# A change to a kernel

A Trainium2 kernel in Tile for eight cores. Each change is traced through the code before it is run; then its result is given, and at the end why.

## The inputs

From the reference program:

~~~python
kernel_name = 'mk_flamingo_gated_d1_seqx_r4_f37d0c'
~~~

The reference program's inputs, by name, type and shape, before any split over the cores:

~~~text
x: bfloat16 [32, 128, 256]
ctx_1024: bfloat16 [32, 128, 256]
g_xattn: bfloat16 [1]
g_ffn: bfloat16 [1]
L0_xattn_w_q: bfloat16 [256, 256]
L0_xattn_b_q: bfloat16 [256]
L0_xattn_w_k: bfloat16 [256, 256]
L0_xattn_b_k: bfloat16 [256]
L0_xattn_w_v: bfloat16 [256, 256]
L0_xattn_b_v: bfloat16 [256]
L0_xattn_w_o: bfloat16 [256, 256]
L0_xattn_b_o: bfloat16 [256]
L0_ffn_W1: bfloat16 [8, 256, 1024]
L0_ffn_b1: bfloat16 [8, 1024]
L0_ffn_W2: bfloat16 [8, 1024, 256]
L0_ffn_b2: bfloat16 [8, 256]
L0_ffn_Wr: bfloat16 [256, 8]
L0_ffn_br: bfloat16 [8]
~~~

## The kernel

This version passes the check below. Parts that the changes do not touch are left out, as marked.

~~~python
import concourse.bass as bass
import concourse.tile as tile
from concourse import mybir
from concourse.masks import make_identity
from concourse.libnrt import CoreAddress, get_dma_mask_from_physical, logical_to_physical_core_id
BF = mybir.dt.bfloat16
# ... lines 7 to 12 stand in the diff
NEG = -1.0e30
def input_shard_spec():
    s8 = ("core_a", "core_b", "hbm")
    return {"x": (s8, None, None), "ctx_1024": (s8, None, None)}
def gather_to_rank0(tc, cc, out, every, ob):
    nc = tc.nc
    out_v = out.rearrange("(r b) s d -> b s r d", b=4)
    for arm in tc.SwitchCoreId([mybir.EngineType.Pool, mybir.EngineType.SP]):
        r = arm.logical % 8
        first = arm.logical - r
        me = int(arm) % 128
        if r:
            to = logical_to_physical_core_id(first, arm.node_id_4)
            addr = CoreAddress.from_physical(to)
            mask = get_dma_mask_from_physical(me, to)
            for b in range(4):
                cc.remote_dma(every[:, b, r], ob[:, b], remote_sem=cc.sems[b], pid=addr.pnc,
                              routing_id=addr.rid, dma_engine_mask=mask)
        else:
            cc.wait_entry_barrier(synchronizes=[])
            inc = sum(bin(get_dma_mask_from_physical(logical_to_physical_core_id(first + p, arm.node_id_4), me)
                          ).count("1") for p in range(1, 8))
            nc.sync.dma_start(out=out_v[0, :, 0], in_=ob[:, 0])
            for b in range(4):
                cc.wait_inc(cc.sems[b], inc, acquire=[every[:, b]])
                if b:
                    nc.sync.dma_start(out=out_v[b, :, 0], in_=ob[:, b])
                nc.sync.dma_start(out=out_v[b, :, 1:8], in_=every[:, b, 1:8])
def kernel(tc, ins, outs):
    nc = tc.nc
    out = outs[0]
    with (
        tc.tile_pool(name="cst", bufs=1) as cst,
        tc.tile_pool(name="big", bufs=1) as big,
        tc.tile_pool(name="wk", bufs=2) as wk,
    ):
        fr_cm = tc.tile_pool(name="fr", bufs=1)
        fr = fr_cm.__enter__()
        ps_cm = tc.tile_pool(name="ps", bufs=1, space=bass.MemoryType.PSUM)
        ps = ps_cm.__enter__()
        ET = mybir.EngineType
        wn = {k: cst.tile([128, 2, 256], BF, name=f"w{k}n") for k in "qkvo"}
        def load_w(eng, k):
            eng.dma_start(out=wn[k][:], in_=ins[f"L0_xattn_w_{k}"].rearrange("(t p) d -> p t d", p=128))
        load_w(nc.scalar, "k")
        xt = fr.tile([128, 4, 256], BF, name="xt")
        nc.sync.dma_start(out=xt[:], in_=ins["x"].rearrange("b s d -> s b d"))
        g0 = cst.tile([128, 2], BF, name="g0")
        nc.gpsimd.dma_start(out=g0[:, 0:1], in_=ins["g_xattn"][:].unsqueeze(0).to_broadcast([128, 1]))
        nc.gpsimd.dma_start(out=g0[:, 1:2], in_=ins["g_ffn"][:].unsqueeze(0).to_broadcast([128, 1]))
        cx = fr.tile([128, 4, 256], BF, name="cx")
        nc.sync.dma_start(out=cx[:], in_=ins["ctx_1024"].rearrange("b s d -> s b d"))
        mh = cst.tile([128, 4], F32, name="mh")
        nc.vector.memset(mh[:], -0.5)
        warm = cst.tile([128, 4], F32, name="warm")
        nc.scalar.activation(warm[:], mh[:], AF.Tanh)
        load_w(nc.scalar, "q")
        load_w(nc.scalar, "v")
        bqk = cst.tile([4, 2, 4, 16], BF, name="bqk")
        for j, k in enumerate("qk"):
            nc.sync.dma_start(out=bqk[:, j], in_=ins[f"L0_xattn_b_{k}"].rearrange("(m i d) -> m i d", m=4, i=4))
        load_w(nc.sync, "o")
        bor = cst.tile([1, 256], BF, name="bor")
        nc.sync.dma_start(out=bor[:], in_=ins["L0_xattn_b_o"][:].unsqueeze(0))
        bvc = cst.tile([128, 2], BF, name="bvc")
        nc.sync.dma_start(out=bvc[:], in_=ins["L0_xattn_b_v"].rearrange("(t p) -> p t", p=128))
        boc = cst.tile([128, 2], BF, name="boc")
        nc.sync.dma_start(out=boc[:], in_=ins["L0_xattn_b_o"].rearrange("(t p) -> p t", p=128))
        brb = cst.tile([128, 8], BF, name="brb")
        nc.sync.dma_start(out=brb[:], in_=ins["L0_ffn_br"][:].unsqueeze(0).to_broadcast([128, 8]))
        wr = cst.tile([128, 2, 8], BF, name="wr")
        nc.sync.dma_start(out=wr[:], in_=ins["L0_ffn_Wr"].rearrange("(t p) e -> p t e", p=128))
        w1 = [big.tile([128, 2, 1024], BF, name=f"w1_{e}") for e in range(8)]
        w2 = [big.tile([128, 8, 256], BF, name=f"w2_{e}") for e in range(8)]
        b1n = cst.tile([64, 128], BF, name="b1n")
        b2n = cst.tile([8, 256], BF, name="b2n")
        for e in range(8):
            nc.sync.dma_start(out=w1[e][:], in_=ins["L0_ffn_W1"][e].rearrange("(t p) h -> p t h", p=128))
            nc.sync.dma_start(out=w2[e][:], in_=ins["L0_ffn_W2"][e].rearrange("(c p) d -> p c d", p=128))
# ... lines 92 to 99 stand in the diff
        wT = {}
        for k in "kq":
            wT[k] = cst.tile([128, 2, 16, 32], BF, name=f"w{k}T")
            nc.vector.memset(wT[k][:], 0.0)
        nc.vector.memset(bpad[:], 0.0)
        nc.vector.memset(bpad[:, 1, :, 16:17], 1.0)
        wT["v"] = cst.tile([128, 2, 256], BF, name="wvT")
        wT["o"] = cst.tile([128, 2, 256], BF, name="woT")
        NM = [fr.tile([128, 4, 4, 32], BF, name=f"NM{b}") for b in range(4)]
        nc.vector.memset(NM[0][:], 0.0)
        nc.vector.memset(NM[1][:], 0.0)
        ones = cst.tile([128, 128], BF, name="ones")
        crow = cst.tile([128, 256], BF, name="crow")
        row0 = cst.tile([128, 128], BF, name="row0")
        msk = big.tile([128, 5, 8], BF, name="msk")
        mk = cst.tile([128, 128], BF, name="mk")
        mk4 = mk[:].unsqueeze(1).to_broadcast([128, 4, 128])
# ... lines 117 to 131 stand in the diff
        QT = fr.tile([128, 4, 512], BF, name="QT")
        KT = fr.tile([128, 4, 512], BF, name="KT")
        qb = cst.tile([128, 2, 4], F32, name="qb")
        xn = fr.tile([128, 4, 256], BF, name="xn")
        x2 = big.tile([128, 4, 256], F32, name="x2")
        x2n = big.tile([128, 4, 256], BF, name="x2n")
        lg = big.tile([128, 4, 8], F32, name="lg")
        mx = big.tile([128, 4, 8], F32, name="mx")
        nws = cst.tile([128, 8], F32, name="nws")
        M = cst.tile([128, 2, 8], BF, name="M")
        wrg = cst.tile([128, 2, 8], BF, name="wrg")
        lgx = cst.tile([128, 4, 8], F32, name="lgx")
        pms = cst.tile([128, 5, 8], F32, name="pms")
        pws = cst.tile([128, 8], F32, name="pws")
        mv2 = cst.tile([128, 4, 2], F32, name="mv2")
        rs2 = cst.tile([128, 4], F32, name="rs2")
        nmr = cst.tile([128, 4], F32, name="nmr")
        mv1 = cst.tile([128, 4, 2], F32, name="mv1")
        rs1 = cst.tile([128, 4], F32, name="rs1")
        PTs = [fr.tile([128, 4, 4, 128], BF, name=f"PT{b}") for b in range(4)]
        def pool_constants():
            nc.gpsimd.memset(mk[:], 0.0)
            nc.gpsimd.affine_select(out=mk[:], in_=mk[:], compare_op=A.is_ge, fill=NEG, base=0,
                                    pattern=[[-1, 128]], channel_multiplier=1)
            for b in range(4):
                nc.gpsimd.memset(Va[b][:, :, 16:17], 1.0)
            nc.gpsimd.memset(ones[:], 1.0)
            nc.gpsimd.memset(crow[:], 0.0)
            nc.gpsimd.memset(row0[:], 0.0)
            nc.gpsimd.memset(row0[0:1], 1.0)
            nc.gpsimd.memset(mkT[:], 0.0)
            nc.gpsimd.affine_select(out=mkT[:], in_=mkT[:], compare_op=A.is_ge, fill=NEG, base=0,
                                    pattern=[[1, 128]], channel_multiplier=-1)
# ... lines 165 to 186 stand in the diff
            nc.vector.tensor_scalar(rs, var, 1e-5, None, A.add)
            nc.gpsimd.tensor_tensor(rs, rs, mh[:, 0:n], A.pow)
        def ln1_stats(h):
            st1 = wk.tile([128, 2, 6], F32, name="st1", tag="st1")
            j0 = 2 * h
            for j in range(2):
                nc.vector.bn_stats(st1[:, j], xt[:, j0 + j])
            for j in range(2):
                nc.vector.bn_aggr(mv1[:, j0 + j], st1[:, j])
            rstd(rs1[:, j0:j0 + 2], mv1[:, j0:j0 + 2, 1], 2)
        def ln1_apply(h):
            for j in (2 * h, 2 * h + 1):
                nc.vector.tensor_scalar(xn[:, j], xt[:, j], mv1[:, j, 0:1], rs1[:, j:j + 1], A.subtract, A.mult)
        def transpose_pair(src_ap, tag="mm"):
            pt = psum([128, 2, 2, 128], BF, "pt", tag)
            for dt in range(2):
                for j in range(2):
                    nc.tensor.transpose(pt[:, dt, j], src_ap[:, j, dt * 128:(dt + 1) * 128], ident[:])
            return pt
        def halves(dst, h):
            return dst[:, :, 256 * h:256 * h + 256].rearrange("p t (j c) -> p t j c", j=2)
        def heads_evict(k, pt):
            nc.scalar.copy(wT[k][:, :, :, 0:16], pt[:].rearrange("p t j (h d) -> p t (j h) d", d=16))
        def project(k, m, src, tag):
            p = psum([128, 512], F32, "p" + k, tag)
            for t in range(2):
                nc.tensor.matmul(p[:], wT[k][:, t, 4 * m:4 * m + 4], src[:, t], start=t == 0, stop=t == 1)
            return p
        sb, tb, pos_, pxs, st = {}, {}, {}, {}, {}
        def S(b, g):
            tok = slice(128 * b, 128 * b + 128)
            t_ = sb[b, g] = [psum([128, 4, 128], F32, "s", "s") for _ in range(2)]
            for ii in range(2):
                nc.tensor.matmul(t_[ii][:], ident[:], mk4, start=True, stop=False)
            for m in range(4):
                for ii in range(2):
                    r = slice(64 * g + 32 * ii, 64 * g + 32 * ii + 32)
                    nc.tensor.matmul(t_[ii][:, m], QT[r, m, tok], KT[r, m, tok], start=False, stop=m == 3)
        def R(b, i):
            nc.vector.tensor_reduce(NM[b][:, :, i, 16:17], sb[b, i // 2][i % 2][:], axis=AX.X, op=A.max,
                                    negate=True)
        def N(b):
            pn = sb[b, "n"] = psum([128, 4, 128], BF, "pn", "mm")
            for m in range(4):
                nc.tensor.transpose(pn[:, m], NM[b][:, m].rearrange("p i d -> p (i d)"), ident[:])
        def Q(b):
            q2 = sb[b, "q"] = wk.tile([128, 4, 128], BF, name="Q2")
            nc.vector.tensor_tensor(q2[:], sb[b, "n"][:], QT[:, :, 128 * b:128 * b + 128], A.add)
        def fill(n):
            for _ in range(n):
                pf = psum([128, 512], F32, "pf", "t")
                nc.tensor.matmul(pf[:], ident[:], mk4, start=True, stop=True)
        def T0(b, g, tag, warm=0):
            t_ = tb[b, g] = [psum([128, 4, 128], F32, "sT", tag) for _ in range(2)]
            for _ in range(warm):
                nc.tensor.matmul(t_[0][:], ident[:], mkT4, start=True, stop=True)
            for ii in range(2):
                nc.tensor.matmul(t_[ii][:], ident[:], mkT4, start=True, stop=False)
        def T(b, g, tag="t"):
            tok = slice(128 * b, 128 * b + 128)
            pre = (b, g) in tb
            t_ = tb[b, g] if pre else [psum([128, 4, 128], F32, "sT", tag) for _ in range(2)]
            tb[b, g] = t_
            for m in range(4):
                for ii in range(2):
                    r = slice(64 * g + 32 * ii, 64 * g + 32 * ii + 32)
                    nc.tensor.matmul(t_[ii][:, m], KT[r, m, tok], sb[b, "q"][r, m], start=not pre,
                                     stop=m == 3 if pre else True)
        def E(b, g):
            for ii in range(2):
                P = PTs[b][:, 2 * g + ii]
                nc.scalar.activation(P, tb[b, g][ii][:], AF.Exp)
                if (b, g) != (3, 1):
                    nc.gpsimd.affine_select(out=P, in_=P, compare_op=A.is_ge, fill=0.0, base=0,
                                            pattern=[[0, 4], [1, 128]], channel_multiplier=-1)
        def V(b):
            po = pos_[b] = psum([128, 16, 17], F32, "po", "mm")
            for i in range(4):
                for m in range(4):
                    nc.tensor.matmul(po[:, 4 * m + i], PTs[b][:, i, m], Va[b][:, 4 * m + i], start=True, stop=True)
        def O(b):
            po = pos_[b]
            ri = wk.tile([128, 16], F32, name="ri")
            nc.vector.reciprocal(ri[:], po[:, :, 16])
            o = st[b, "O"] = wk.tile([128, 16, 16], BF, name="O")
            nc.vector.tensor_tensor(o[:], po[:, :, 0:16], ri[:].unsqueeze(2).to_broadcast([128, 16, 16]), A.mult)
        def P(b, vec=False):
            o = st[b, "O"]
            pt = psum([128, 2, 128], BF, "ptO", "mm")
            for t in range(2):
                nc.tensor.transpose(pt[:, t], o[:, 8 * t:8 * t + 8].rearrange("p h d -> p (h d)"), ident[:])
            OT = st[b, "OT"] = wk.tile([128, 2, 128], BF, name="OT")
            if vec:
                nc.vector.tensor_copy(OT[:], pt[:])
            else:
                nc.scalar.copy(OT[:], pt[:])
        def X0(h):
            px = psum([128, 2, 256], F32, "px", "s")
            nc.tensor.matmul(px[:], ident[:], xt[:, 2 * h:2 * h + 2], start=True, stop=False)
            nc.tensor.matmul(px[:], row0[:], crow[:].unsqueeze(1).to_broadcast([128, 2, 256]), start=False,
                             stop=True)
            for j in range(2):
                st[2 * h + j, "px"] = px[:, j]
        def X(b):
            OT, px = st[b, "OT"], st[b, "px"]
            for t in range(2):
                nc.tensor.matmul(px, OT[:, t], wT["o"][:, t], start=False, stop=t == 1, skip_group_check=True)
            pl = st[b, "pl"] = psum([128, 8], F32, "pl", "mm")
            for t in range(2):
                nc.tensor.matmul(pl[:], OT[:, t], M[:, t], start=t == 0, stop=t == 1)
        def B(b):
            st2 = wk.tile([128, 6], F32, name="st2")
            nc.vector.bn_stats(st2[:], st[b, "px"])
            nc.vector.tensor_tensor(lgx[:, b], lgx[:, b], st[b, "pl"][:], A.add)
            nc.vector.bn_aggr(mv2[:, b], st2[:])
        def C(h):
            r = slice(2 * h, 2 * h + 2)
            rstd(rs2[:, r], mv2[:, r, 1], 2)
            for b in (2 * h, 2 * h + 1):
                nc.vector.scalar_tensor_tensor(lg[:, b], nws[:], mv2[:, b, 0:1], lgx[:, b], A.mult, A.add)
        def D(h):
            r = slice(2 * h, 2 * h + 2)
            two = (2 * h, 2 * h + 1)
            for b in two:
                nc.vector.scalar_tensor_tensor(lg[:, b], lg[:, b], rs2[:, b:b + 1], brb[:], A.mult, A.add)
            for b in two:
                nc.vector.max(mx[:, b], lg[:, b])
            nc.vector.scalar_tensor_tensor(nmr[:, r], mv2[:, r, 0], -1.0, rs2[:, r], A.mult, A.mult)
            nc.vector.tensor_tensor(msk[:, r], lg[:, r], mx[:, r, 1:2].to_broadcast([128, 2, 8]), A.is_ge)
# ... lines 316 to 322 stand in the diff
                pb_ = st["rc"] = psum([128, 512], F32, "prc", "mm")
                pm = pb_[:, 0:64].rearrange("p (a e) -> p a e", e=8)
                for t in range(2):
                    for c in range(2):
                        nc.tensor.matmul(pm[:, t], wn["o"][:, c, 128 * t:128 * t + 128], wr[:, c], start=c == 0,
                                         stop=c == 1)
                for c in range(2):
                    nc.tensor.matmul(pm[:, 2], ones[:], wr[:, c], start=c == 0, stop=c == 1)
                for b in range(4):
                    for c in range(2):
                        nc.tensor.matmul(pm[:, 3 + b], xnT[:, c, 128 * b:128 * b + 128], wr[:, c], start=c == 0,
                                         stop=c == 1)
                for t in range(2):
                    nc.tensor.matmul(pb_[0:1, 256:512], bvc[:, t:t + 1], wT["o"][:, t], start=t == 0, stop=t == 1)
                nc.scalar.mul(M[:], pm[:, 0:2], tg[:, 0:1])
                nc.scalar.copy(pms[:], pm[:, 2:7])
                return
            pb_ = st["rc"]
            pw_ = pb_[:, 64:72]
            for t in range(2):
                nc.tensor.matmul(pw_, bvc[:, t:t + 1].to_broadcast([128, 128]), M[:, t], start=t == 0, stop=False)
            for c in range(2):
                nc.tensor.matmul(pw_, boc[:, c:c + 1].to_broadcast([128, 128]), wrg[:, c], start=False,
                                 stop=c == 1)
        def router_constants3():
            pb_ = st["rc"]
            nc.vector.tensor_copy(pws[:], pb_[:, 64:72])
            nc.vector.scalar_tensor_tensor(crow[0:1], bor[:], tg[0:1, 0:1], pb_[0:1, 256:512], A.mult, A.add)
        def router_constants2():
            nc.vector.tensor_scalar(nws[:], pms[:, 0], -1.0, None, A.mult)
            sd1 = wk.tile([128, 4], F32, name="sd1")
            nc.vector.reciprocal(sd1[:], rs1[:])
            t1 = wk.tile([128, 4, 8], F32, name="t1")
            nc.vector.tensor_tensor(lgx[:], pms[:, 1:5], sd1[:].unsqueeze(2).to_broadcast([128, 4, 8]), A.mult)
            nc.vector.tensor_tensor(t1[:], nws[:].unsqueeze(1).to_broadcast([128, 4, 8]),
                                    mv1[:, :, 0:1].to_broadcast([128, 4, 8]), A.mult)
            nc.vector.tensor_tensor(t1[:], pws[:].unsqueeze(1).to_broadcast([128, 4, 8]), t1[:], A.subtract)
            nc.vector.tensor_tensor(lgx[:], lgx[:], t1[:], A.add)
        with tc.manual_schedule(engines={ET.PE, ET.Activation, ET.DVE}):
            for _ in range(6):
                pw0 = psum([128, 512], F32, "pw0", "t")
                nc.tensor.matmul(pw0[:], wT["k"][:, 0, 0:4], wT["k"][:, 0], start=True, stop=True)
            ln1_stats(0)
            ln1_stats(1)
            heads_evict("k", transpose_pair(wn["k"][:]))
            pool_constants()
            pc = [transpose_pair(cx[:, 2 * h:2 * h + 2]) for h in range(2)]
            nc.scalar.copy(halves(cxT[:], 0), pc[0][:])
            nc.vector.tensor_copy(halves(cxT[:], 1), pc[1][:])
            heads_evict("q", transpose_pair(wn["q"][:], "t"))
            nc.vector.tensor_copy(bpad[:, :, :, 0:16], bqk[:])
            pb0 = psum([128, 2, 4], BF, "pb0", "t")
            for j in range(2):
                nc.tensor.transpose(pb0[:, j], bpad[:, j].rearrange("p i d -> p (i d)"), ident[0:4, 0:4])
            ln1_apply(0)
            nc.vector.tensor_scalar(qb[:, 0], pb0[:, 0], 0.25, None, A.mult)
            nc.vector.tensor_copy(qb[:, 1], pb0[:, 1])
            ln1_apply(1)
            def k_evict(m, p, vec=False):
                if vec:
                    nc.vector.tensor_scalar(KT[:, m], p[:], qb[:, 1, m:m + 1], None, A.add)
                else:
                    nc.scalar.activation(KT[:, m], p[:], AF.Identity, bias=qb[:, 1, m:m + 1])
            def q_evict(m, p, vec):
                if vec:
                    nc.vector.tensor_scalar(QT[:, m], p[:], 0.25, qb[:, 0, m:m + 1], A.mult, A.add)
# ... lines 389 to 402 left out
            def VV(b, tag):
                pv = psum([128, 256], F32, "pv", tag)
# ... lines 405 to 407 left out
                nc.scalar.copy(Va[b][:, :, 0:16], pv[:].rearrange("p (h d) -> p h d", d=16))
            S(0, 0)
            S(0, 1)
            R(0, 0)
            R(0, 1)
            VV(0, "t")
            VV(1, "t")
            S(1, 0)
            R(0, 2)
            R(0, 3)
            nc.scalar.activation(tg[:], g0[:], AF.Tanh)
            N(0)
            pwo = transpose_pair(wn["o"][:])
            nc.scalar.mul(halves(wT["o"][:], 0), pwo[:], tg[:, 0:1])
            nc.scalar.mul(wrg[:], wr[:], tg[:, 0:1])
            S(1, 1)
            R(1, 0)
            Q(0)
            R(1, 1)
            T(0, 0)
            E(0, 0)
            router_constants(0)
            VV(2, "mm")
            S(2, 0)
            R(1, 2)
            R(1, 3)
            T(0, 1)
            E(0, 1)
            N(1)
            router_constants(1)
            S(2, 1)
            R(2, 0)
            Q(1)
            R(2, 1)
            VV(3, "mm")
            T(1, 0)
            E(1, 0)
            S(3, 0)
            R(2, 2)
            R(2, 3)
            router_constants3()
            T(1, 1)
            E(1, 1)
            N(2)
            S(3, 1)
            R(3, 0)
            Q(2)
            R(3, 1)
            V(0)
            T(2, 0)
            E(2, 0)
            T(2, 1, "s")
            E(2, 1)
            V(1)
            R(3, 2)
            O(0)
            R(3, 3)
            T0(3, 1, "s", 3)
            N(3)
            O(1)
            Q(3)
            T(3, 0)
            E(3, 0)
# ... lines 471 to 476 stand in the diff
            X(0)
            X0(1)
            X(1)
            B(0)
            V(2)
            O(2)
            B(1)
            fill(2)
            P(2)
            C(0)
            V(3)
            O(3)
            X(2)
            fill(2)
            P(3)
# ... lines 492 to 648 stand in the diff
~~~

## The check

Each version is built for the chip and then run in the instruction-level simulator with its race detector on. The run must end, and the outputs must be finite and agree with the reference within bounds. A version can fail by a data race, a semaphore race, a deadlock, NaN or inf, wrong values, a read of memory that it has not written, or a refusal by the build. The simulator fills memory that was never written with NaN and refuses most reads of bytes that still belong to an earlier tile. Tile gives a tile its slot at its first write; tiles of one tag take their slots in the order in which the code first writes them, while other ready work may be reordered; a deadlock over slots is found when the kernel is built.

## Change 1, to the kernel above

~~~diff
--- before.py
+++ after.py
@@ -7,6 +7,7 @@
 F32 = mybir.dt.float32
 F16 = mybir.dt.float16
 I32 = mybir.dt.int32
+U16 = mybir.dt.uint16
 A = mybir.AluOpType
 AF = mybir.ActivationFunctionType
 AX = mybir.AxisListType
@@ -92,8 +93,8 @@
             if e == 0:
                 nc.sync.dma_start(out=b1n[:], in_=ins["L0_ffn_b1"].rearrange("e (c p) -> (e c) p", p=128))
                 nc.sync.dma_start(out=b2n[:], in_=ins["L0_ffn_b2"][:])
-        kr = {ET.PE: {1: nc.tensor.to_reg(1)}, ET.Activation: {1: nc.scalar.to_reg(1)},
-              ET.DVE: {k: nc.vector.to_reg(k) for k in (1, 2, 512)}}
+        kr = {et: {k: eng.to_reg(k) for k in (1, 2)}
+              for eng, et in ((nc.tensor, ET.PE), (nc.scalar, ET.Activation), (nc.vector, ET.DVE))}
         ident = cst.tile([128, 128], BF, name="ident")
         make_identity(nc, ident[:])
         bpad = cst.tile([4, 2, 4, 32], BF, name="bpad")
@@ -117,15 +118,21 @@
         mkT = cst.tile([128, 128], BF, name="mkT")
         mkT4 = mkT[:].unsqueeze(1).to_broadcast([128, 4, 128])
         Va = [fr.tile([128, 16, 17], BF, name=f"Va{b}") for b in range(4)]
-        io0 = cst.tile([128, 512], F16, name="io0")
         io1 = cst.tile([128, 512], F16, name="io1")
         ut = cst.tile([128, 128], BF, name="ut")
-        pid_i = cst.tile([128, 1], F32, name="pid_i")
-        AUX = cst.tile([128, 4, 136], BF, name="AUX")
-        Ycat = big.tile([128, 2, 1536], BF, name="Ycat")
-        RB = big.tile([128, 1536], BF, name="RB")
-        xe_t = [big.tile([128, 3, 512], BF, name=f"xe{k}") for k in range(3)]
-        ye_t = [big.tile([128, 2, 512], BF, name=f"ye{k}") for k in range(2)]
+        io16 = cst.tile([128, 16], F16, name="io16")
+        io64 = cst.tile([128, 64], F16, name="io64")
+        tid = cst.tile([128, 4], F16, name="tid")
+        sel_lo = cst.tile([128, 16], F16, name="sel_lo")
+        rep = cst.tile([16, 128], F16, name="rep")
+        sel_hi = cst.tile([128, 8], F16, name="sel_hi")
+        xT = big.tile([128, 1536, 2], BF, name="xT")
+        XG = big.tile([128, 1536, 2], BF, name="XG")
+        YC = big.tile([128, 3072, 2], BF, name="YC")
+        ix1 = cst.tile([128, 65], U16, name="ix1")
+        ix2 = cst.tile([128, 4, 17], U16, name="ix2")
+        xe_t = [big.tile([128, 512, 2], BF, name=f"xe{k}") for k in range(3)]
+        ye_t = [big.tile([128, 512, 2], BF, name=f"ye{k}") for k in range(2)]
         tg = cst.tile([128, 2], F32, name="tg")
         cxT = fr.tile([128, 2, 512], BF, name="cxT")
         xnT = fr.tile([128, 2, 512], BF, name="xnT")
@@ -165,22 +172,21 @@
             nc.gpsimd.memset(NM[2][:], 0.0)
             nc.gpsimd.memset(NM[3][:], 0.0)
             nc.gpsimd.memset(msk[:, 4], 0.0)
-            nc.gpsimd.iota(io0[:], pattern=[[1, 512]], base=0, channel_multiplier=0,
+            nc.gpsimd.iota(io16[:], pattern=[[1, 16]], base=0, channel_multiplier=0,
+                           allow_small_or_imprecise_dtypes=True)
+            nc.gpsimd.iota(io64[:], pattern=[[1, 64]], base=0, channel_multiplier=0,
+                           allow_small_or_imprecise_dtypes=True)
+            nc.gpsimd.iota(tid[:], pattern=[[128, 4]], base=0, channel_multiplier=1,
                            allow_small_or_imprecise_dtypes=True)
             nc.gpsimd.iota(io1[:], pattern=[[1, 512]], base=1, channel_multiplier=0,
                            allow_small_or_imprecise_dtypes=True)
             nc.gpsimd.affine_select(out=ut[:], in_=ones[:], compare_op=A.is_gt, fill=0.0, base=0,
                                     pattern=[[1, 128]], channel_multiplier=-1)
-            nc.gpsimd.iota(pid_i[:], pattern=[[0, 1]], base=0, channel_multiplier=1,
-                           allow_small_or_imprecise_dtypes=True)
-            nc.gpsimd.memset(AUX[:], 0.0)
-            nc.gpsimd.tensor_copy(AUX[:, :, 32:40], pid_i[:].unsqueeze(1).to_broadcast([128, 4, 8]))
-            for j in range(4):
-                nc.gpsimd.memset(AUX[:, j, 64:72], float(j))
-            for t_ in xe_t:
-                nc.gpsimd.memset(t_[:, 2], 0.0)
-            for t_ in ye_t:
-                nc.gpsimd.memset(t_[:], 0.0)
+            for t_ in (xT[:, 0:512], xT[:, 1024:1536], XG[:, 1026:1536], ye_t[0][:], ye_t[1][:],
+                       YC[:, 0:1024], YC[:, 2048:3072]):
+                nc.gpsimd.memset(t_, 0.0)
+            nc.gpsimd.memset(ix1[:, 64:65], 1024)
+            nc.gpsimd.memset(ix2[:, :, 16:17], 2048)
         def psum(shape, dt, nm, tag):
             return ps.tile(shape, dt, name=nm, tag=tag, bufs={"s": 4, "t": 2, "mm": 2}[tag])
         def rstd(rs, var, n):
@@ -316,7 +322,13 @@
             for b in two:
                 nc.scalar.activation(x2n[:, b], st[b, "px"], AF.Identity, bias=nmr[:, b:b + 1],
                                      scale=rs2[:, b:b + 1])
-            for b in two:
+        def TX(b):
+            pt = psum([128, 2, 128], BF, "ptX", "mm")
+            for t in range(2):
+                nc.tensor.transpose(pt[:, t], x2n[:, b, 128 * t:128 * t + 128], ident[:])
+            nc.scalar.copy(xT[:, 512 + 128 * b:640 + 128 * b].rearrange("p c t -> p t c"), pt[:])
+        def X2(h):
+            for b in (2 * h, 2 * h + 1):
                 nc.scalar.copy(x2[:, b], st[b, "px"])
         def router_constants(part):
             if part == 0:
@@ -471,6 +483,11 @@
             T(3, 1)
             E(3, 1)
             router_constants2()
+            nc.vector.tensor_copy(rep[:].rearrange("l (h m) -> l h m", m=16),
+                                  ident[0:16, 0:16].unsqueeze(1).to_broadcast([16, 8, 16]))
+            with nc.allow_low_precision("0/1 rows"):
+                nc.vector.tensor_reduce(sel_lo[:], ident[:].rearrange("p (h l) -> p l h", l=16), axis=AX.X, op=A.add)
+                nc.vector.tensor_reduce(sel_hi[:], ident[:].rearrange("p (h l) -> p h l", l=16), axis=AX.X, op=A.add)
             P(0, True)
             P(1, True)
             X0(0)
@@ -492,157 +509,198 @@
             D(0)
             B(2)
             X(3)
-            fill(6)
             B(3)
+            TX(0)
+            TX(1)
+            X2(0)
+            pp = psum([128, 5, 8], F32, "pp", "mm")
+            nc.tensor.matmul(pp[:], ones[:], msk[:, 4:5].to_broadcast([128, 5, 8]), start=True, stop=False)
+            def count(i):
+                nc.tensor.matmul(pp[:, i + 1:5], ones[:], msk[:, i:i + 1].to_broadcast([128, 4 - i, 8]),
+                                 start=False, stop=False, skip_group_check=True)
+            count(0)
+            count(1)
+            pb1 = psum([128, 80], BF, "pb1", "mm")
+            nc.tensor.transpose(pb1[:, 0:64], b1n[:], ident[0:64, 0:64])
+            for t in range(2):
+                nc.tensor.transpose(pb1[:, 64 + 8 * t:72 + 8 * t], b2n[:, 128 * t:128 * t + 128], ident[0:8, 0:8])
+            b1T = cst.tile([128, 80], F32, name="b1T")
+            nc.scalar.copy(b1T[:], pb1[:])
             C(1)
+            fill(4)
             D(1)
-        pp = ps.tile([128, 5, 8], F32, name="pp", tag="t", bufs=2)
-        nc.tensor.matmul(pp[:], ones[:], msk[:, 4:5].to_broadcast([128, 5, 8]), start=True, stop=False)
-        for i in range(4):
-            nc.tensor.matmul(pp[:, i + 1:5], ones[:], msk[:, i:i + 1].to_broadcast([128, 4 - i, 8]),
-                             start=False, stop=False, skip_group_check=True)
-        nc.tensor.matmul(pp[:], ut[:], msk[:], start=False, stop=True)
-        ci = big.tile([1, 2, 8], I32, name="ci")
-        nc.vector.tensor_scalar(ci[:, 0], pp[0:1, 4], 1.0, None, A.max)
-        pos1 = big.tile([128, 4, 8], F32, name="pos1")
-        nc.vector.scalar_tensor_tensor(pos1[:], pp[:, 0:4], 1.0, msk[:, 0:4], A.add, A.mult)
-        G0 = wk.tile([128, 4, 512], BF, name="G", tag="G", bufs=2)
-        for j in range(4):
-            nc.vector.tensor_scalar(G0[:, j], io1[:], pos1[:, j, 0:1], None, A.is_equal)
-        cb = big.tile([1, 2, 8], F32, name="cb")
-        nc.vector.tensor_copy(cb[:, 0], pp[0:1, 4])
-        cum = big.tile([1, 8], F32, name="cum")
-        nc.vector.tensor_tensor_scan(cum[:], ones[0:1, 0:8], cb[:, 0], 0.0, A.mult, A.add)
-        nc.vector.tensor_tensor(cb[:, 1], cum[:], cb[:, 0], A.subtract)
-        nc.vector.tensor_scalar(ci[:, 1], cb[:, 1], 1024.0, None, A.min)
-        why = "counts and bases come from 0/1 masks over 512 tokens"
-        _, cnts = nc.values_load_multi_w_load_instructions(
-            ci[:, 0], engines=[ET.PE, ET.Activation, ET.DVE], min_val=1, max_val=512,
-            skip_runtime_bounds_check_because=why)
-        _, bases = nc.values_load_multi_w_load_instructions(
-            ci[:, 1], engines=[ET.DVE], min_val=0, max_val=1024, skip_runtime_bounds_check_because=why)
-        ew = big.tile([128, 4, 8], F32, name="ew")
-        nc.vector.tensor_tensor(ew[:], lg[:], mx[:, :, 0:1].to_broadcast([128, 4, 8]), A.subtract)
-        nc.scalar.activation(ew[:], ew[:], AF.Exp)
-        nc.vector.tensor_tensor(ew[:], ew[:], msk[:, 0:4], A.mult)
-        sm = big.tile([128, 4], F32, name="sm")
-        nc.vector.tensor_reduce(sm[:], ew[:], axis=AX.X, op=A.add)
-        nc.vector.reciprocal(sm[:], sm[:])
-        nc.vector.tensor_scalar(sm[:], sm[:], tg[:, 1:2], None, A.mult)
-        nc.vector.tensor_tensor(AUX[:, :, 0:8], ew[:], sm[:].unsqueeze(2).to_broadcast([128, 4, 8]), A.mult)
-        pb1 = ps.tile([128, 64], BF, name="pb1", tag="mm", bufs=2)
-        nc.tensor.transpose(pb1[:], b1n[:], ident[0:64, 0:64])
-        b1T = cst.tile([128, 64], F32, name="b1T")
-        nc.scalar.copy(b1T[:], pb1[:])
+            count(2)
+            count(3)
+            nc.tensor.matmul(pp[:], ut[:], msk[:], start=False, stop=True)
+            ew = big.tile([128, 4, 8], F32, name="ew")
+            nc.vector.tensor_tensor(ew[:], lg[:], mx[:, :, 0:1].to_broadcast([128, 4, 8]), A.subtract)
+            nc.scalar.activation(ew[:], ew[:], AF.Exp)
+            TX(2)
+            TX(3)
+            ci = big.tile([1, 2, 8], I32, name="ci")
+            nc.vector.tensor_scalar(ci[:, 0], pp[0:1, 4], 1.0, None, A.max)
+            pos1 = big.tile([128, 4, 8], F32, name="pos1")
+            nc.vector.scalar_tensor_tensor(pos1[:], pp[:, 0:4], 1.0, msk[:, 0:4], A.add, A.mult)
+            G0 = wk.tile([128, 4, 512], BF, name="G", tag="G", bufs=2)
+            for j in range(4):
+                nc.vector.tensor_scalar(G0[:, j], io1[:], pos1[:, j, 0:1], None, A.is_equal)
+            cum = big.tile([128, 8], F32, name="cum")
+            nc.vector.tensor_tensor_scan(cum[:], ones[:, 0:8], pp[:, 4], 0.0, A.mult, A.add)
+            base = big.tile([128, 8], F32, name="base")
+            nc.vector.tensor_tensor(base[:], cum[:], pp[:, 4], A.subtract)
+            nc.vector.tensor_scalar(ci[:, 1], base[0:1], 1024.0, None, A.min)
+            why = "counts and bases come from 0/1 masks over 512 tokens"
+            _, cnts = nc.values_load_multi_w_load_instructions(
+                ci[:, 0], engines=[ET.PE, ET.Activation, ET.DVE], min_val=1, max_val=512,
+                skip_runtime_bounds_check_because=why)
+            _, bases = nc.values_load_multi_w_load_instructions(
+                ci[:, 1], engines=[ET.DVE], min_val=0, max_val=1024, skip_runtime_bounds_check_because=why)
+            abs1 = big.tile([128, 4, 8], F32, name="abs1")
+            top = big.tile([128, 4, 8], F32, name="top")
+            sl = big.tile([128, 3, 8], I32, name="sl")
+            oh_lo = big.tile([128, 8, 16], F16, name="oh_lo")
+            oh_hi = big.tile([128, 8, 64], F16, name="oh_hi")
+            sh = big.tile([128, 8, 8], F16, name="sh")
+            def token_slots():
+                bm = wk.tile([128, 4, 8], F32, name="bm")
+                nc.vector.tensor_tensor(bm[:], msk[:, 0:4], base[:].unsqueeze(1).to_broadcast([128, 4, 8]), A.mult)
+                nc.vector.tensor_tensor(abs1[:], pos1[:], bm[:], A.add)
+                for j in range(4):
+                    nc.vector.max(top[:, j], abs1[:, j])
+            def slot_digits():
+                nc.vector.tensor_scalar(sl[:, 0].rearrange("p (j a) -> p j a", a=2), top[:, :, 0:2], 1.0, None,
+                                        A.subtract)
+                nc.vector.tensor_scalar(sl[:, 1], sl[:, 0], 15, None, A.bitwise_and)
+                nc.vector.tensor_scalar(sl[:, 2], sl[:, 0], 4, None, A.arith_shift_right)
+                nc.vector.tensor_tensor(oh_lo[:], sl[:, 1].unsqueeze(2).to_broadcast([128, 8, 16]),
+                                        io16[:].unsqueeze(1).to_broadcast([128, 8, 16]), A.is_equal)
+                nc.vector.tensor_tensor(oh_hi[:], sl[:, 2].unsqueeze(2).to_broadcast([128, 8, 64]),
+                                        io64[:].unsqueeze(1).to_broadcast([128, 8, 64]), A.is_equal)
+                lo4 = oh_lo[:].rearrange("p (j a) l -> p j (a l)", a=2)
+                nc.vector.tensor_tensor(lo4, lo4, tid[:].unsqueeze(2).to_broadcast([128, 4, 32]), A.mult)
         ps_cm.__exit__(None, None, None)
         fr_cm.__exit__(None, None, None)
         bk_cm = tc.tile_pool(name="bk", bufs=1, reuse_waits="tile")
         bk = bk_cm.__enter__()
         ps2_cm = tc.tile_pool(name="ps2", bufs=1, space=bass.MemoryType.PSUM, reuse_waits="tile")
         ps = ps2_cm.__enter__()
-        shp = {}
+        shp, hTs, pys, phs = {}, {}, {}, {}
+        wgt = big.tile([128, 4, 2], F32, name="wgt")
         def set_shapes(e):
-            pr, ar, vr = nc.tensor.shape_register(e), nc.scalar.shape_register(e), nc.vector.shape_register(e)
-            v2 = nc.vector.shape_register(8 + e)
-            one = (kr[ET.DVE][1], kr[ET.DVE][1])
-            n1, s5 = (kr[ET.DVE][1], cnts[e]), kr[ET.DVE][512]
-            nc.vector.move_shape([vr, v2], [[n1, one, one, one], [n1, (s5, kr[ET.DVE][2]), one, one]])
-            for eng, reg, et in ((nc.tensor, pr, ET.PE), (nc.scalar, ar, ET.Activation)):
-                k1 = kr[et][1]
-                eng.move_shape([reg], [[(k1, cnts[e]), (k1, k1), (k1, k1), (k1, k1)]])
-            shp[e] = (pr, ar, vr, v2)
-        hTs = {}
-        def gather(e):
-            set_shapes(e)
-            pr, ar, vr, v2 = shp[e]
+            shp[e] = {}
+            for eng, et in ((nc.tensor, ET.PE), (nc.scalar, ET.Activation), (nc.vector, ET.DVE)):
+                n, k1, k2 = cnts[e], kr[et][1], kr[et][2]
+                one = (k1, k1)
+                regs = shp[e][et] = [eng.shape_register(2 * e), eng.shape_register(2 * e + 1)]
+                eng.move_shape(regs, [[(k1, n), one, one, one], [(k2, n), one, one, one]])
+        def onehot(e):
+            vr = shp[e][ET.DVE][0]
             G = wk.tile([128, 4, 512], BF, name="G", tag="G", bufs=2) if e else G0
             for j in range(4 if e else 0):
                 nc.vector.tensor_scalar(G[:, j].shape_from_register(vr), io1[:].shape_from_register(vr),
                                         pos1[:, j, e:e + 1], None, A.is_equal)
-            pg = ps.tile([128, 3, 512], F32, name="pg", tag="pg", bufs=1)
-            for k in range(3):
-                for j in range(4):
-                    lhs = x2n[:, j, 128 * k:128 * k + 128] if k < 2 else AUX[:, j, e:e + 128]
-                    nc.tensor.matmul(pg[:, k].shape_from_register(pr), lhs, G[:, j].shape_from_register(pr),
-                                     start=j == 0, stop=j == 3)
-            xe = xe_t[e % 3]
-            nc.vector.tensor_copy(xe[:, 0:2].shape_from_register(v2), pg[:, 0:2].shape_from_register(v2))
-            nc.vector.tensor_copy(xe[:, 2].shape_from_register(vr), pg[:, 2].shape_from_register(vr))
-            nc.vector.tensor_copy(RB[:, bass.ds(bases[e], 512)], xe[:, 2])
-        pys = {}
+            return G
+        def gather(e, G):
+            pr, (vr, v2) = shp[e][ET.PE][0], shp[e][ET.DVE]
+            pg = ps.tile([128, 2, 512], F32, name="pg", tag="py", bufs=2)
+            for j in range(4):
+                for k in range(2):
+                    nc.tensor.matmul(pg[:, k].shape_from_register(pr), x2n[:, j, 128 * k:128 * k + 128],
+                                     G[:, j].shape_from_register(pr), start=j == 0, stop=j == 3)
+            for k in range(2):
+                nc.vector.tensor_copy(xe_t[e % 3][:, :, k].shape_from_register(v2), pg[:, k].shape_from_register(vr))
+        def take(e):
+            nc.vector.tensor_copy(xe_t[e % 3][:], XG[:, bass.ds(bases[e], 512)])
         def ffn1_chunk(e, c):
-            pr, ar, vr, v2 = shp[e]
-            xe = xe_t[e % 3]
+            (pr, pr2), ar = shp[e][ET.PE], shp[e][ET.Activation][0]
             if c == 0:
                 hTs[e] = wk.tile([128, 8, 512], BF, name="hT", tag="hT", bufs=2)
-            ph = ps.tile([128, 512], F32, name="ph", tag="ph", bufs=3)
+            ph = ps.tile([128, 512], F32, name="ph", tag="ph", bufs=4)
             for t in range(2):
                 nc.tensor.matmul(ph[:].shape_from_register(pr), w1[e][:, t, 128 * c:128 * c + 128],
-                                 xe[:, t].shape_from_register(pr), start=t == 0, stop=t == 1)
+                                 xe_t[e % 3][:, :, t].shape_from_register(pr2), start=t == 0, stop=t == 1)
             nc.scalar.activation(hTs[e][:, c].shape_from_register(ar), ph[:].shape_from_register(ar),
                                  AF.Gelu, bias=b1T[:, 8 * e + c:8 * e + c + 1])
         def ffn2_chunk(e, c):
-            pr, ar, vr, v2 = shp[e]
+            pr, (vr, v2) = shp[e][ET.PE][0], shp[e][ET.DVE]
             if c == 0:
-                pys[e] = ps.tile([128, 2, 512], F32, name="py", tag="py", bufs=1)
+                pys[e] = ps.tile([128, 2, 512], F32, name="py", tag="py", bufs=2)
             for t in range(2):
                 nc.tensor.matmul(pys[e][:, t].shape_from_register(pr), w2[e][:, c, 128 * t:128 * t + 128],
                                  hTs[e][:, c].shape_from_register(pr), start=c == 0, stop=c == 7)
             if c == 7:
                 ye = ye_t[e % 2]
-                nc.vector.tensor_copy(ye[:].shape_from_register(v2), pys[e][:].shape_from_register(v2))
-                nc.vector.tensor_copy(Ycat[:, :, bass.ds(bases[e], 512)], ye[:])
-        def slot_tables():
-            pr_ = ps.tile([128, 8, 128], BF, name="pr_", tag="pg", bufs=1)
-            for k in range(8):
-                nc.tensor.transpose(pr_[:, k], RB[:, 128 * k:128 * k + 128], ident[:])
-            nc.vector.tensor_copy(sc[:], pr_[:].rearrange("p k (a c) -> p k a c", c=32)[:, :, 0:3, 0])
-            nc.vector.scalar_tensor_tensor(tid[:], sc[:, :, 2], 128.0, sc[:, :, 1], A.mult, A.add)
-            for k in range(8):
-                nc.vector.tensor_scalar(GT[:, k], io0[:], tid[:, k:k + 1], None, A.is_equal)
-        def b2_term(b):
-            pw = ps.tile([8, 128], BF, name="pw", tag="ph", bufs=3)
-            nc.tensor.transpose(pw[:], AUX[:, b, 0:8], ident[:])
-            wT8 = wk.tile([8, 128], BF, name="wT8")
-            nc.vector.tensor_copy(wT8[:], pw[:])
-            pb = ps.tile([128, 256], F32, name="pb", tag="ph", bufs=3)
-            nc.tensor.matmul(pb[:], wT8[:], b2n[:], start=True, stop=True)
-            nc.vector.tensor_tensor(x2[:, b], pb[:], x2[:, b], A.add)
-        sc = big.tile([128, 8, 3], F32, name="sc")
-        tid = big.tile([128, 8], F32, name="tid")
-        GT = bk.tile([128, 8, 512], BF, name="GT")
-        gather(0)
-        gather(1)
-        for c in range(8):
-            ffn1_chunk(0, c)
-        for e in range(8):
-            if e + 2 < 8:
-                gather(e + 2)
-            if e == 6:
-                slot_tables()
-            for c in range(8):
-                if e + 1 < 8:
-                    ffn1_chunk(e + 1, c)
-                if 2 <= e < 6 and c == 4:
-                    b2_term(e - 2)
-                ffn2_chunk(e, c)
-        Yn = bk.tile([128, 8, 256], BF, name="Yn")
-        for k in range(8):
-            pt = ps.tile([128, 256], BF, name="ptY", tag="ph", bufs=3)
-            for t in range(2):
-                nc.tensor.transpose(pt[:, 128 * t:128 * t + 128], Ycat[:, t, 128 * k:128 * k + 128], ident[:])
-            if k % 2:
-                nc.scalar.mul(Yn[:, k], pt[:], sc[:, k, 0:1])
-            else:
-                nc.vector.tensor_scalar(Yn[:, k], pt[:], sc[:, k, 0:1], None, A.mult)
+                for t in range(2):
+                    nc.vector.tensor_scalar(ye[:, :, t].shape_from_register(v2), pys[e][:, t].shape_from_register(vr),
+                                            b1T[:, 64 + 8 * t + e:65 + 8 * t + e], None, A.add)
+                nc.vector.tensor_copy(YC[:, bass.ds(1024 + bases[e], 512)], ye[:])
+        def index_lists():
+            pi = ps.tile([16, 2, 64], F32, name="pi", tag="ph", bufs=4)
+            for q in range(8):
+                nc.tensor.matmul(pi[:, 0], oh_lo[:, q], oh_hi[:, q], start=q == 0, stop=q == 7)
+            nc.tensor.matmul(pi[:, 1], sel_lo[:], sh[:], start=True, stop=True)
+            ii = wk.tile([16, 2, 64], F16, name="ii")
+            nc.vector.tensor_copy(ii[:], pi[:])
+            pi = ps.tile([128, 2, 64], F32, name="pi2", tag="ph", bufs=4)
+            nc.tensor.matmul(pi[:], rep[:], ii[:], start=True, stop=True)
+            nc.vector.tensor_scalar(ix1[:, 0:64], pi[:, 0], 2.0, 1024.0, A.mult, A.add)
+            nc.vector.tensor_scalar(ix2[:, :, 0:16], pi[:, 1].rearrange("p (j c) -> p j c", c=16), 2.0, 2048.0,
+                                    A.mult, A.add)
+            for a, b in ((0, 384), (384, 768), (768, 1026)):
+                nc.gpsimd.indirect_copy(XG[:, a:b], xT[:], ix1[:, a // 16:(b + 15) // 16], True)
+        def slot_rows():
+            nc.vector.tensor_tensor(sh[:], sel_hi[:].unsqueeze(1).to_broadcast([128, 8, 8]),
+                                    sl[:, 0].unsqueeze(2).to_broadcast([128, 8, 8]), A.mult)
+        def gate_weights():
+            nc.vector.tensor_tensor(ew[:], ew[:], msk[:, 0:4], A.mult)
+            sm = wk.tile([128, 4], F32, name="sm")
+            nc.vector.tensor_reduce(sm[:], ew[:], axis=AX.X, op=A.add)
+            nc.vector.reciprocal(sm[:], sm[:])
+            nc.vector.tensor_scalar(sm[:], sm[:], tg[:, 1:2], None, A.mult)
+            nc.vector.tensor_tensor(ew[:], ew[:], sm[:].unsqueeze(2).to_broadcast([128, 4, 8]), A.mult)
+            for a in range(2):
+                eq = wk.tile([128, 4, 8], F32, name="eq")
+                nc.vector.tensor_tensor(eq[:], abs1[:], top[:, :, a:a + 1].to_broadcast([128, 4, 8]), A.is_equal)
+                nc.vector.tensor_tensor(eq[:], eq[:], ew[:], A.mult)
+                nc.vector.tensor_reduce(wgt[:, :, a], eq[:], axis=AX.X, op=A.add)
+        with tc.manual_schedule(engines={ET.PE, ET.Activation, ET.DVE}):
+            set_shapes(0)
+            set_shapes(1)
+            gather(0, G0)
+            token_slots()
+            G1 = onehot(1)
+            for c in range(4):
+                ffn1_chunk(0, c)
+            slot_digits()
+            slot_rows()
+            gather(1, G1)
+            for c in range(4, 8):
+                ffn1_chunk(0, c)
+            index_lists()
+            for e in range(2, 8):
+                set_shapes(e)
+            for e in range(8):
+                for c in range(8):
+                    if e + 1 < 8:
+                        ffn1_chunk(e + 1, c)
+                    ffn2_chunk(e, c)
+                    if c == 3 and e + 2 < 8:
+                        take(e + 2)
+                if e == 0:
+                    gate_weights()
         ob = bk.tile([128, 4, 256], BF, name="ob")
         every = bk.tile([128, 4, 8, 256], BF, name="every")
         with tc.collective(replica_groups=[list(range(8))], shared_outs=[every[:]], sems=4) as cc:
             for b in range(4):
-                pc = ps.tile([128, 256], F32, name="pc", tag="ph", bufs=3)
-                for k in range(8):
-                    nc.tensor.matmul(pc[:], GT[:, k, 128 * b:128 * b + 128], Yn[:, k], start=k == 0, stop=k == 7)
-                nc.vector.tensor_tensor(ob[:, b], pc[:], x2[:, b], A.add)
+                yg = bk.tile([128, 258, 2], BF, name=f"yg{b}")
+                nc.gpsimd.indirect_copy(yg[:], YC[:], ix2[:, b], True)
+                pt = ps.tile([128, 2, 256], BF, name="ptY", tag="ph", bufs=4)
+                for a in range(2):
+                    for t in range(2):
+                        nc.tensor.transpose(pt[:, a, 128 * t:128 * t + 128], yg[:, 128 * a:128 * a + 128, t], ident[:])
+                acc = wk.tile([128, 256], F32, name="acc")
+                nc.vector.scalar_tensor_tensor(acc[:], pt[:, 0], wgt[:, b, 0:1], x2[:, b], A.mult, A.add)
+                nc.vector.scalar_tensor_tensor(ob[:, b], pt[:, 1], wgt[:, b, 1:2], acc[:], A.mult, A.add)
             gather_to_rank0(tc, cc, out, every, ob)
         ps2_cm.__exit__(None, None, None)
         bk_cm.__exit__(None, None, None)
~~~

### Trace

1. Hunks in order.
 - Constants: `U16` is added, and `kr` holds registers 1 and 2 on PE, ACT and DVE.
 - Tiles: `io0`, `pid_i`, `AUX`, `Ycat` and `RB` go. `io16`, `io64`, `tid`, `sel_lo`, `rep`, `sel_hi`, `xT`, `XG`, `YC`, `ix1` and `ix2` come. `xe_t` and `ye_t` become `[128, 512, 2]`.
 - `pool_constants`: new iotas and memsets.
 - `D`: its last loop, the copy of `px` into `x2`, moves into a new `X2(h)`. `TX(b)` is new (tag "mm").
 - Near line 471: `rep`, `sel_lo` and `sel_hi` are built on DVE.
 - Tail: `pp`, `pb1`, the counts and the slot arithmetic enter the manual schedule. The expert loop uses `YC`, `XG` and index lists. The output uses `indirect_copy` and two `scalar_tensor_tensor` per b.

2. PSUM, first pool. Tags are "s" 4, "t" 2 and "mm" 2, which is 8 banks. The "mm" order in the tail is `ptX`, `ptX`, `pp`, `pb1`, `ptX`, `ptX`. Could `pp`, held until `base` is computed, starve `TX(2)` or `TX(3)`? The readers of `pp` are `ci`, `pos1`, `cum` and `base` on DVE, and none needs a `TX` result. `pb1` is released by `nc.scalar.copy(b1T[:], pb1[:])`, which precedes the `Exp` on ACT. Either slot comes free without PE's later work, so there is no cycle.

3. Does `pp` keep its accumulation? The `first_mm` matmul writes `pp[:]` against the zero mask `msk[:, 4:5]`, and every later matmul into it has `start=False`. `pb1` and the `fill` tiles sit in other banks, so no other start clears its bits. The counts for i=2 and 3 follow `D(1)`, which writes `msk[:, 2:4]`. This closes.

4. PSUM, second pool. `pg` and `py` share a tag of 2 slots, each `[128, 2, 512]` F32, 4 KiB or two banks: 4 banks. "ph" has 4 slots of one bank. The total is 8. In "py" order, `gather(0)`, `gather(1)`, then `py` for e=0 to 7, each is drained by DVE before a third is wanted. `pi`, `pi2` and `ptY` use "ph" and each has a reader; `ptY` is 2·256 BF = 1 KiB.

5. Accumulation in `pi`. `pi[:, 0]` runs q=0..7 and closes; only then does `pi[:, 1]` start in the same bank. The second start clears bits, not data, as the Trainium skill's PSUM page states, and nothing more is added to `pi[:, 0]`. The data survives.

6. Index arithmetic. `sl[:, 0]` is a slot 0..1023. Its digits give lo 0..15 and hi 0..63. `oh_lo` is multiplied by `tid` (0..511), exact in F16. `ix1` is 2·token + 1024, so the row pair begins at row 512 of `xT`, where `TX(b)` writes `512 + 128 * b` through `640 + 128 * b`. The filler index 1024 is row 512, also written. `ix2` is 2·slot + 2048, row 1024 of `YC`, matching `1024 + bases[e]`. The copies for (0,384), (384,768) and (768,1026) use index columns 0..24, 24..48 and 48..65; `ix1` has 65.

7. Extents of `XG` and `YC`. `take(e)` reads `bases[e]` to `bases[e]+512`, at most 1536. Rows 0..1025 come from the indirect copies, and 1026..1535 from the memset. `YC` writes reach 1024+1024+512 = 2560 of 3072. Rows 0..1023 and 2048..3071 are zeroed, and experts fill 1024..2047. The `xe_t` tails beyond a count are not read: the matmuls of experts 0 and 1 run under shape registers.

8. Order of expert writes to `YC`. Expert e copies all 512 rows of `ye`, so rows past its count are overwritten by expert e+1. All eight copies are on DVE in the order e=0..7. The last valid writer of a slot is its owner, so it closes.

9. Pool operands. `indirect_copy` reads `xT`, `ix1`, `YC` and `ix2`, all SBUF, so the ban on PSUM for GpSimd is met. Output `yg` is `[128, 258, 2]`, and 17 index columns hold 272 entries, enough for 258.

10. `sel_lo`, `sel_hi` and `rep`: written on DVE under `allow_low_precision` before `X0`, read in `index_lists` and `slot_rows`. `b1T` is 80 wide; columns 64+8t+e reach 79. `wgt`, `abs1`, `top` and `ew` are written by `token_slots`, `gate_weights` and the earlier tail before the final read.

11. SBUF. `xT`, `XG` and `YC` add 24,576 bytes per partition. `Ycat`, `RB`, `io0` and `AUX` return 11,328, `xe_t` returns 3,072, and `GT` plus `Yn` return 12,288 from `bk`, while four `yg` take 4,128. Summed over all pools that is 2,016 bytes more; the peak grows by more, since `bk` opens only after `fr` closes and its saving does not offset the growth in `big`.

12. `x2`. The removed lines in `D` were `for b in two:` with `nc.scalar.copy(x2[:, b], st[b, "px"])`. With `D(0)` and `D(1)` they wrote b=0,1 and b=2,3. In the new text that copy is in `def X2(h)` with `for b in (2 * h, 2 * h + 1)`. Who calls it? After `TX(0)` and `TX(1)` comes `X2(0)`, writing `x2[:, 0]` and `x2[:, 1]`. After `D(1)` come `count(2)`, `count(3)`, the `ut` matmul, `ew`, `TX(2)`, `TX(3)`, then `ci`. No `X2(1)` stands there.

13. Could another line write `x2[:, 2]` and `x2[:, 3]`? The old `b2_term`, which added into `x2`, is gone. No memset names `x2`; the memset list in `pool_constants` covers `xT`, `XG`, `ye_t` and `YC`. The left-out lines 389 to 407 stand before `S(0, 0)`, long before `px` for b=2,3 exists, and the change leaves them alone. The tail is printed whole in the diff. So half of `x2` has no writer.

14. Is it read? The output loop runs b=0..3: `nc.vector.scalar_tensor_tensor(acc[:], pt[:, 0], wgt[:, b, 0:1], x2[:, b], A.mult, A.add)`. For b=0 and 1 the bytes were written by `X2(0)`. For b=2 it reads 1 KiB per partition that nothing wrote, and again for b=3. `x2` is a `big` tile with its own bytes, so they hold the NaN fill.

15. Forecast. Space, PSUM slots, indices and orders close where printed lines show them. The one fault is certain on every schedule: without `X2(1)`, `acc` at b=2 reads never-written bytes of `x2`. It should be met as a read of unwritten memory.

Verdict before the run: it reads memory that it has not written, or goes out of bounds (chance of passing: 4 in 100).

### Result

The version read memory that it had not written, or went out of bounds.

~~~text
concourse.bass_interp.WorkerFailure: Worker process crashed during simulation: 1 (exit code 1), 2 (exit code 1), 3 (exit code 1), 4 (exit code 1), 5 (exit code 1), 6 (exit code 1), 7 (exit code 1), 8 (exit code 1)
Worker 1 raised RuntimeError: Attempt to read data for sbuf tensor x2_244 (id: 84) accessed memory that's uninitialized
(The other workers' errors are in this exception's `raised`, and on stderr.)
~~~

## Trying a fix

Steps 12 to 15 found it: the message's uninitialized read of `x2` (printed as `x2_244`) is the read in `acc` for b=2, with no `X2(1)` anywhere. A repair can copy both halves of the second `px` before `ps_cm` closes; after `TX(3)` keeps the transposes first.

~~~diff
--- before.py
+++ after.py
@@ -538,4 +538,5 @@
             TX(2)
             TX(3)
+            X2(1)
             ci = big.tile([1, 2, 8], I32, name="ci")
             nc.vector.tensor_scalar(ci[:, 0], pp[0:1, 4], 1.0, None, A.max)
~~~

`X2(1)` copies `st[2, "px"]` and `st[3, "px"]` into `x2[:, 2]` and `x2[:, 3]`, so all four output blocks read written bytes. Both values are complete after `X(2)` and `X(3)`, and no later tile takes their "s" slot before the pool closes. The copies run on ACT and wait for no later PE work, and no space is added. The remaining risk is a second fault in the new index path, behind the first read. Chance of passing: 88 in 100.

The patched version was refused by the build.

~~~text
(IndirectCopy: I-1558)Source Kernel "test_kernel:timed_kernel"File "kernel.py",line 697 [INTERNAL_ERROR] [NCC_IXCG864] ISA check failed - Please open a support ticket at https:/issues/new. You may also be able to obtain more information using the 'XLA_IR_DEBUG' and 'XLA_HLO_DEBUG' environment variables.
~~~

### A second try, on top of the first

The uninitialized read of `x2` no longer shows; the build now refuses an `IndirectCopy`, named `I-1558`, at line 697. Counted from the last hunk with one line added, that is the copy into `yg`; the message prints no failed condition. Its nearest relative, the `XG` copy of rows 768 to 1026, also writes 258 pairs through 17 index columns. Two things differ: the source `YC` spans 3072·2 = 6144 elements against 3072 of `xT`, and `ix2[:, b]` starts at 34·b bytes, against 0, 48 and 96 for `ix1`. The source extent is the likely cause, the start a possible one. A repair should match both: rows 512 to 2047 of `YC` give 3072 elements, with indices based at 2·512 = 1024, and index rows of 32 columns start at multiples of 64 bytes.

~~~diff
--- before.py
+++ after.py
@@ -131,5 +131,5 @@
         YC = big.tile([128, 3072, 2], BF, name="YC")
         ix1 = cst.tile([128, 65], U16, name="ix1")
-        ix2 = cst.tile([128, 4, 17], U16, name="ix2")
+        ix2 = cst.tile([128, 4, 32], U16, name="ix2")
         xe_t = [big.tile([128, 512, 2], BF, name=f"xe{k}") for k in range(3)]
         ye_t = [big.tile([128, 512, 2], BF, name=f"ye{k}") for k in range(2)]
@@ -187,5 +187,5 @@
                 nc.gpsimd.memset(t_, 0.0)
             nc.gpsimd.memset(ix1[:, 64:65], 1024)
-            nc.gpsimd.memset(ix2[:, :, 16:17], 2048)
+            nc.gpsimd.memset(ix2[:, :, 16:17], 1024)
         def psum(shape, dt, nm, tag):
             return ps.tile(shape, dt, name=nm, tag=tag, bufs={"s": 4, "t": 2, "mm": 2}[tag])
@@ -646,5 +646,5 @@
             nc.tensor.matmul(pi[:], rep[:], ii[:], start=True, stop=True)
             nc.vector.tensor_scalar(ix1[:, 0:64], pi[:, 0], 2.0, 1024.0, A.mult, A.add)
-            nc.vector.tensor_scalar(ix2[:, :, 0:16], pi[:, 1].rearrange("p (j c) -> p j c", c=16), 2.0, 2048.0,
+            nc.vector.tensor_scalar(ix2[:, :, 0:16], pi[:, 1].rearrange("p (j c) -> p j c", c=16), 2.0, 1024.0,
                                     A.mult, A.add)
             for a, b in ((0, 384), (384, 768), (768, 1026)):
@@ -695,5 +695,5 @@
             for b in range(4):
                 yg = bk.tile([128, 258, 2], BF, name=f"yg{b}")
-                nc.gpsimd.indirect_copy(yg[:], YC[:], ix2[:, b], True)
+                nc.gpsimd.indirect_copy(yg[:], YC[:, 512:2048], ix2[:, b, 0:17], True)
                 pt = ps.tile([128, 2, 256], BF, name="ptY", tag="ph", bufs=4)
                 for a in range(2):
~~~

The `yg` copies now have the source, index and output extents of the last `XG` copy. Slot 1023 gives index 2·1023 + 1024 = 3070, the last pair of the 1536 rows, and the filler 1024 names row 1024 of `YC`. `ix2` grows by 120 bytes per partition. The new base is applied in both writers of `ix2`. The risk is that the refused condition lies in something the two copies share. Chance of passing: 80 in 100.

The patched version passed the check.

The patched version, not run on a chip, passes both the build and the simulator. The refusal is gone, so the last patch cures it. This pass does not separate the smaller source extent from the aligned index rows. `X2(1)` cures the unwritten read. No overlap or part of the change is given up. "Two things differ" is false: the destination starts differ too, `XG` at row 768 against row 0 of each `yg`.

## Why change 1 failed

The first rule comes from the check and the message: a `scalar_tensor_tensor` that reads never-written bytes, as here those of `x2`, fails. Before the change, the last loop of `D(h)` kept it, since `D(0)` and `D(1)` filled all four b of `x2`.

The second fault is a refusal of the form of an instruction, which comes from the build. The rule borne out is only this: the copy into `yg` must have operands in a form that the ISA check accepts, and 3072 source elements with index rows starting at multiples of 64 bytes are such a form. Whether the limit is on the extent or on the index start, neither the message nor this pass tells. Before the change no `indirect_copy` stood in the tail; matmuls with `GT` and `Yn` gathered the rows.

A chip would be harmed by the first fault: nothing in the code supplies the residual for b = 2 and 3, so `ob` for those would be built on whatever bytes lay there (not run). The second would not reach a chip, as the build refuses it.

The trace in hindsight. The forecast was right for the change as run, but step 15's "The one fault" is false: behind it the build refused the copy into `yg`. Step 9 looked at memory space and index count, not at the source extent or the index start. Step 10 also errs, with no bearing: it puts `rep` under `allow_low_precision`, but its `tensor_copy` stands before that `with`, which holds only the two reduces into `sel_lo` and `sel_hi`. Steps 12 to 14 decided the first fault. The pass settles that the patched version's outputs agree with the reference; it does not test alone the 6144-element source or the index starts at 34·b bytes.

To carry over. When a per-half loop is split out of a helper into its own function, count its calls against the calls of the old helper: each half of the tile it wrote must still have a writer before the loop that reads all of it. For a new instruction, compare each use's operand extents and starts with a use that is accepted; the right memory and enough indices are not the whole of its form.
